# Overlapping the third layer norm's first half with the attention output projection across the ScalarE, VectorE and TensorE streams

A Trainium2 kernel in raw Bass, reviewed for correctness before it was run.

## The reference

~~~python
import numpy as np
import jax
import jax.numpy as jnp
def _softmax(x, axis=-1):
    return jax.nn.softmax(x, axis=axis)
def _gelu(x):
    return jax.nn.gelu(x, approximate=True)
def _silu(x):
    return jax.nn.silu(x)
def _sigmoid(x):
    return jax.nn.sigmoid(x)
def _layernorm(x, axis=-1, eps=1e-05):
    m = jnp.mean(x, axis=axis, keepdims=True)
    v = jnp.var(x, axis=axis, keepdims=True)
    return (x - m) / jnp.sqrt(v + eps)
def _scatter_add(tgt, idx, src, axis=0):
    return tgt.at[idx].add(src)
def _segment_sum(src, seg, n):
    return jax.ops.segment_sum(src, seg, n)
kernel_name = 'mk_macaron_d1_jaxref_r8_b28879'
def setup_inputs(seed: int=0):
    np.random.seed(seed)
    _w = jnp.asarray
    def _L0_attn_setup():
        import jax, jax.numpy as jnp
        import numpy as np
        D_MODEL = 256
        D_HEAD = 128
        N_HEADS = 16
        D_LATENT = 64
        B = 2
        S = 256
        key = jax.random.key(seed)
        ks = jax.random.split(key, 6)
        sc = 0.02
        return {'x': jax.random.normal(ks[0], (B, S, D_MODEL), jnp.float32), 'W_down': jax.random.normal(ks[1], (D_LATENT, D_MODEL), jnp.float32) * sc, 'W_uk': jax.random.normal(ks[2], (N_HEADS * D_HEAD, D_LATENT), jnp.float32) * sc, 'W_uv': jax.random.normal(ks[3], (N_HEADS * D_HEAD, D_LATENT), jnp.float32) * sc, 'W_q': jax.random.normal(ks[4], (N_HEADS * D_HEAD, D_MODEL), jnp.float32) * sc, 'W_o': jax.random.normal(ks[5], (D_MODEL, N_HEADS * D_HEAD), jnp.float32) * sc}
    _L0_attn_in = _L0_attn_setup()
    def _L0_ffn_setup():
        import jax, jax.numpy as jnp
        import numpy as np
        import math
        NUM_EXPERTS = 12
        TOP_K = 2
        CAP_FACTOR = 1.25
        key = jax.random.key(seed)
        k0, k1, k2, k3, k4 = jax.random.split(key, 5)
        B, S, H, F = (4, 512, 256, 32)
        hidden_states = jax.random.normal(k0, (B, S, H), jnp.float32)
        gate_w = jax.random.normal(k1, (NUM_EXPERTS, H), jnp.float32) * 0.02
        w1 = jax.random.normal(k2, (NUM_EXPERTS, F, H), jnp.float32) * 0.02
        w2 = jax.random.normal(k3, (NUM_EXPERTS, H, F), jnp.float32) * 0.02
        w3 = jax.random.normal(k4, (NUM_EXPERTS, F, H), jnp.float32) * 0.02
        return dict(hidden_states=hidden_states, gate_w=gate_w, w1=w1, w2=w2, w3=w3)
    _L0_ffn_in = _L0_ffn_setup()
    _d = {'L0_attn_x': _L0_attn_in['x'], 'L0_attn_W_down': _L0_attn_in['W_down'], 'L0_attn_W_uk': _L0_attn_in['W_uk'], 'L0_attn_W_uv': _L0_attn_in['W_uv'], 'L0_attn_W_q': _L0_attn_in['W_q'], 'L0_attn_W_o': _L0_attn_in['W_o'], 'L0_ffn_gate_w': _L0_ffn_in['gate_w'], 'L0_ffn_w1': _L0_ffn_in['w1'], 'L0_ffn_w2': _L0_ffn_in['w2'], 'L0_ffn_w3': _L0_ffn_in['w3']}
    _x0 = _d['L0_attn_x']
    _d['L0_attn_x'] = jax.random.normal(jax.random.fold_in(jax.random.key(seed), 1), (2, 512, 256), dtype=_x0.dtype)
    del _x0
    return _d
def reference(L0_attn_x, L0_attn_W_down, L0_attn_W_uk, L0_attn_W_uv, L0_attn_W_q, L0_attn_W_o, L0_ffn_gate_w, L0_ffn_w1, L0_ffn_w2, L0_ffn_w3):
    def _L0_attn_ref(x, W_down, W_uk, W_uv, W_q, W_o):
        import jax, jax.numpy as jnp
        import numpy as np
        D_MODEL = 256
        D_HEAD = 128
        N_HEADS = 16
        D_LATENT = 64
        B = 2
        S = 256
        b, s, _ = x.shape
        h, dh = (N_HEADS, D_HEAD)
        latents = x @ W_down.T
        keys = latents @ W_uk.T
        values = latents @ W_uv.T
        q = (x @ W_q.T).reshape(b, s, h, dh).transpose(0, 2, 1, 3)
        k = keys.reshape(b, s, h, dh).transpose(0, 2, 1, 3)
        v = values.reshape(b, s, h, dh).transpose(0, 2, 1, 3)
        scores = jnp.einsum('bhqd,bhkd->bhqk', q, k) / jnp.sqrt(jnp.float32(dh))
        causal = jnp.tril(jnp.ones((s, s), dtype=bool))
        scores = jnp.where(causal, scores, -jnp.inf)
        attn = jax.nn.softmax(scores, axis=-1)
        ctx = jnp.einsum('bhqk,bhkd->bhqd', attn, v)
        ctx = ctx.transpose(0, 2, 1, 3).reshape(b, s, h * dh)
        return ctx @ W_o.T
    def _L0_ffn_ref(hidden_states, gate_w, w1, w2, w3):
        import jax, jax.numpy as jnp
        import numpy as np
        import math
        NUM_EXPERTS = 12
        TOP_K = 2
        CAP_FACTOR = 1.25
        B, S, H = hidden_states.shape
        T = B * S
        E = gate_w.shape[0]
        cap = math.ceil(T / E * CAP_FACTOR)
        x = hidden_states.reshape(T, H)
        logits = x @ gate_w.T
        probs = jax.nn.softmax(logits, axis=-1)
        rw, sel = jax.lax.top_k(probs, TOP_K)
        rw = rw / rw.sum(axis=-1, keepdims=True)
        ar_cap = jnp.arange(cap)
        ar_flat = jnp.arange(TOP_K * T, dtype=jnp.int32)
        def per_expert(e, we1, we2, we3):
            mask = sel.T == e
            fm = mask.ravel()
            pos = jnp.cumsum(fm) - 1
            slot_idx = jnp.where(fm & (pos < cap), pos, cap)
            buf = jnp.zeros(cap + 1, jnp.int32).at[slot_idx].set(ar_flat)
            flat = buf[:cap]
            valid = ar_cap < fm.sum()
            tok = flat % T
            slot = flat // T
            xs = x[tok]
            h = jax.nn.silu(xs @ we1.T * (xs @ we3.T)) @ we2.T
            w = jnp.where(valid, rw[tok, slot], 0.0)
            return (tok, h * w[:, None])
        toks, contribs = jax.vmap(per_expert)(jnp.arange(E), w1, w2, w3)
        out = jnp.zeros((T, H), x.dtype).at[toks.ravel()].add(contribs.reshape(-1, H))
        return out.reshape(B, S, H)
    x = L0_attn_x
    x = x + 0.5 * _L0_ffn_ref(_layernorm(x, axis=-1), L0_ffn_gate_w, L0_ffn_w1, L0_ffn_w2, L0_ffn_w3)
    x = x + _L0_attn_ref(_layernorm(x, axis=-1), L0_attn_W_down, L0_attn_W_uk, L0_attn_W_uv, L0_attn_W_q, L0_attn_W_o)
    x = x + 0.5 * _L0_ffn_ref(_layernorm(x, axis=-1), L0_ffn_gate_w, L0_ffn_w1, L0_ffn_w2, L0_ffn_w3)
    return x
_drawn_inputs = setup_inputs
def setup_inputs(seed=0):
    import zlib
    import numpy as np
    out = dict(_drawn_inputs(seed))
    spreads = {}
    factors = {'L0_attn_W_down': 7.206,
     'L0_attn_W_uk': 8.0,
     'L0_attn_W_uv': 6.324,
     'L0_attn_W_q': 8.0,
     'L0_attn_W_o': 6.436,
     'L0_ffn_gate_w': 8.0,
     'L0_ffn_w1': 8.0,
     'L0_ffn_w2': 8.0,
     'L0_ffn_w3': 8.0}
    for name, (base, spread) in spreads.items():
        noise = np.random.default_rng([zlib.crc32(name.encode()), seed]).standard_normal(out[name].shape)
        drawn = base * np.exp(spread * noise) if base else spread * noise
        out[name] = jnp.asarray(drawn.astype(out[name].dtype))
    for name, factor in factors.items():
        out[name] = (out[name] * factor).astype(out[name].dtype)
    return out
~~~

## The kernel before

This version passed the check below.

Parts that the change does not touch are left out, as marked.

~~~python
import concourse.bass as bass
from concourse import mybir
from contextlib import ExitStack
def bass_macaron_moe_mla_moe(
    nc: bass.Bass,
    x_in: bass.AP,
    W_down: bass.AP,
    W_uk: bass.AP,
    W_uv: bass.AP,
    W_q: bass.AP,
    W_o: bass.AP,
    gate_w: bass.AP,
    w1: bass.AP,
    w2: bass.AP,
    w3: bass.AP,
    out: bass.AP,
):
    F32 = mybir.dt.float32
    BF16 = mybir.dt.bfloat16
    FP16 = mybir.dt.float16
    I32 = mybir.dt.int32
    ALU = mybir.AluOpType
    ACT = mybir.ActivationFunctionType
    AX = mybir.AxisListType
    P = 128
    B, SEQ, D = x_in.shape
    T = B * SEQ
    NB = T // P
    SB = SEQ // P
    DC = D // P
    HALF = T // 2
    HB = HALF // P
    E, F, _ = w1.shape
    EF = E * F
    FC = EF // P
    EPC = P // F
    CAP = -(-T * 5 // (E * 4))
    LAT = W_down.shape[0]
    H = W_uk.shape[0] // P
    NP = H // 2
    SCALE = 1.0 / float(P) ** 0.5
    EPS = 1e-5
    HUGE = 1.5e38
    HEAD_UNITS = [[(0, 2, 0), (0, 0, 3 * P)], [(0, 3, 0)], [(0, 1, 0), (1, 1, 2 * P)],
                  [(1, 2, 0), (1, 0, 3 * P)], [(1, 3, 0)]]
    HU = len(HEAD_UNITS)
    UNITS = 2 * HU
    SEQ_DONE = {2: 0, 4: 1}
    SCORE_BANK = [0, 1, 2, 0, 1, 2, 0, 1, 2, 1]
    CTX_T_BANK = [(0, 7), (1, 2)]
    OUT_BANK = [3, 4]
    HELD_BY = [-4, -1, -2, 0, 1, 2, 3, 4, 5, 7]
# ... lines 53 to 55 left out
    with ctx:
        def sb(name, shape, dt):
            return ctx.enter_context(nc.sbuf_tensor(name, shape, dt))
        def sem(name):
            return ctx.enter_context(nc.semaphore(name))
# ... lines 61 to 68 left out
        X = sb("X", [P, NB, D], F32)
# ... lines 70 to 133 left out
        bank = [ctx.enter_context(nc.psum_tensor(f"bank{i}", [P, 512], F32)) for i in range(8)]
# ... lines 135 to 196 left out
        chi_last = sem("chi_last")
        clo_last = sem("clo_last")
        cT_ps = sem("cT_ps")
        cThi_ready = sem("cThi_ready")
# ... lines 201 to 213 left out
        N_W = 2 * DC + 3
        GATE_AT = D + DC * LAT
# ... lines 216 to 222 left out
        def _(sp):
            sp.dma_start(X[:, 0:HB // 2, :], x_d[:, 0:HB // 2, :]).then_inc(ld["x0"], 16)
            sp.dma_start(w3n[:, :, :], w3.rearrange("e f d -> (e f) d").rearrange("(j p) d -> p j d", p=P)).then_inc(ld["w3"], 16)
            sp.dma_start(gaten[:, :], gate_w).then_inc(ld["gate"], 16)
# ... lines 227 to 234 left out
            sp.wait_ge(woT_hi, 8)
            with sp.Fori(0, NP) as i:
                for t in range(2):
                    sp.wait_ge(u_lo, i * 2 + (t + 1))
# ... lines 239 to 247 left out
        def _(pool):
# ... lines 249 to 287 left out
            pool.wait_ge(n_hi, 4)
            with pool.Fori(0, H - 1) as h:
                for b in range(B):
                    pool.wait_ge(ctx_free, h * B + (B + b + 1))
# ... lines 292 to 297 left out
        def _(act):
            act.dma_start(X[:, HB // 2:HB, :], x_d[:, HB // 2:HB, :]).then_inc(ld["x0"], 16)
            act.dma_start(w1n[:, :, :], w1.rearrange("e f d -> (e f) d").rearrange("(j p) d -> p j d", p=P)).then_inc(ld["w1"], 16)
            act.dma_start(X[:, HB:NB, :], x_d[:, HB:NB, :]).then_inc(ld["x1"], 16)
            def layernorm_std(i, t):
                act.wait_ge(var_ready[i], t + 1)
                half = slice(t * HB, (t + 1) * HB)
                nc.scalar.activation(std[:, half], ve[:, half], ACT.Sqrt).then_inc(std_ready[i], 1)
            def split_xT(L, t):
                for c in range(DC):
                    act.wait_ge(xT_32[L] if t else xT_ps[2 * L], DC * t + c + 1)
                    nc.scalar.copy(xT_hi[:, c, tokens(t)], xT[:, c, tokens(t)] if t else bank[6 + c][:, :]).then_inc(xThi_ready[2 * L], 1)
                if t == 0:
                    for c in range(DC):
                        nc.scalar.copy(xT[:, c, tokens(t)], bank[6 + c][:, :]).then_inc(xT_32[L], 1)
            def ffn(L):
                def copy_h1(s):
                    act.wait_ge(h_ps[L], s + 1)
                    if s >= 2:
                        act.wait_ge(z_ready[L], s - 1)
                    nc.scalar.copy(h1c[:, s % 2, :], bank[2 * (s % 2)][:, :]).then_inc(h1_ready[L], 1)
                def silu(s):
                    t, j = divmod(s, FC)
                    act.wait_ge(z_ready[L], s + 1)
                    nc.scalar.activation(g[:, j, tokens(t)], g[:, j, tokens(t)], ACT.Silu).then_inc(silu_ready[L], 1)
                def split_h(s):
                    t, j = divmod(s, FC)
                    act.wait_ge(hw_ready[L], s + 1)
                    nc.scalar.copy(hT_hi[:, j, tokens(t)], g[:, j, tokens(t)]).then_inc(hThi_ready[L], 1)
                copy_h1(0)
# ... lines 328 to 330 left out
                silu(1)
                act.wait_ge(dlt_ready[L], 1)
                nc.scalar.activation(e2[:, :], dlt[:, :], ACT.Exp).then_inc(e2_ready[L], 1)
                copy_h1(2)
# ... lines 335 to 347 left out
            for k, (src, dst) in enumerate(weight_splits()):
                act.wait_ge(w_ps, N_W if k >= N_W - 2 else k + 1)
                nc.scalar.copy(dst[0], src).then_inc(w_hi, 1)
                if k == 2 * DC - 1:
                    split_xT(0, 0)
            layernorm_std(0, 1)
            ffn(0)
            for k in range(4):
                act.wait_ge(m_ps, k + 1)
                c, hg = divmod(k, 2)
                nc.scalar.activation(Mq[0][:, c, 8 * hg:8 * hg + 8, :].rearrange("p h l -> p (h l)"), bank[4 + k][:, :],
                                     ACT.Copy, scale=SCALE).then_inc(m_hi, 1)
                if k < 2:
                    layernorm_std(1, k)
            for k in range(2 * DC):
                t, c = divmod(k, DC)
                act.wait_ge(xT_ps[1], k + 1)
                nc.scalar.copy(xT_hi[:, c, tokens(t)], bank[k][:, :]).then_inc(xThi_ready[1], 1)
            def split_woT(k):
                act.wait_ge(woT_ps, k + 1)
                nc.scalar.copy(woT[0][:, 2 * k:2 * k + 2, :].rearrange("p h d -> p (h d)"), bank[4 + k % 3][:, :]).then_inc(woT_hi, 1)
            def split_N(k):
                act.wait_ge(n_ps, k + 1)
                nc.scalar.copy(Nv[0][:, 2 * k:2 * k + 2, :].rearrange("p h d -> p (h d)"), bank[3 + k][:, :]).then_inc(n_hi, 1)
            def split_queries(i, t):
                if not isinstance(i, int):
                    act.wait_ge(u_moved[t], i * 64)
                act.wait_ge(u_ps, i * 2 + (t + 1))
                nc.scalar.copy(stage[:, 0, 0, tokens(t)], bank[7][:, :]).then_inc(u_hi, 1)
            def exponent(i, j):
                u = j % UNITS
                act.wait_ge(max_ready, i * UNITS + (j + 1))
                for n, (b, q, at) in enumerate(HEAD_UNITS[u % HU]):
                    cols = slice(at, at + P * (q + 1))
                    last = nc.scalar.activation(prob[:, u % 2, cols], bank[SCORE_BANK[u]][:, cols], ACT.Exp,
                                                bias=nmax[:, u, n:n + 1])
                last.then_inc(prob_ready, 1)
            def split(i, j):
                act.wait_ge(pT_ps, i * UNITS + (j + 1))
                nc.scalar.copy(pT_hi[:, j % 2, :], bank[3 + j % 2][:, :]).then_inc(pThi_ready, 1)
            def attention_step(i, j, queries=True):
                if not beyond(i, j + 3):
                    exponent(i, j + 3)
                if queries and j in (1, 3):
                    split_queries(i + 1, j // 2)
                if not beyond(i, j + 2):
                    split(i, j + 2)
            for k in range(3):
                split_woT(k)
            split_queries(0, 0)
            for k in range(3, 8):
                split_woT(k)
            for t in range(2):
                act.wait_ge(lat_ps, t + 1)
                nc.scalar.copy(latT_hi[:, tokens(t)], bank[t][:, :]).then_inc(lat_hi, 1)
            split_queries(0, 1)
            act.wait_ge(lat_ps, 3)
            nc.scalar.copy(lat[:, :, 0:LAT], bank[2][:, :].rearrange("p (n l) -> p n l", n=NB)).then_inc(lat_hi, 1)
            for k in range(4):
                split_N(k)
            exponent(0, 0)
            exponent(0, 1)
            split(0, 0)
            exponent(0, 2)
            split(0, 1)
            attention_step(0, 0)
            with act.Fori(0, NP - 1) as i:
                for j in range(1, UNITS + 1):
                    attention_step(i, j)
            for j in range(1, UNITS - 2):
                attention_step(NP - 1, j, queries=False)
            def split_last_context(b):
                act.wait_ge(ctx_free, (H - 1) * B + B + b + 1)
                nc.scalar.copy(c_hi[:, SB * b:SB * (b + 1), (H - 1) * LAT:H * LAT], cst[:, b, :, :]).then_inc(chi_last, 1)
            def context_hi(r, waited):
                act.wait_ge(cT_ps, waited)
                nc.scalar.copy(stage[:, r, 0, :], bank[CTX_T_BANK[r][0]][:, :].bitcast(BF16)).then_inc(cThi_ready, 1)
            split_last_context(0)
            context_hi(0, 1)
            split_last_context(1)
            with act.Fori(0, NB // 2 - 1) as i:
                context_hi(1, i * 2 + 2)
                context_hi(0, i * 2 + 3)
            context_hi(1, NB)
            layernorm_std(2, 0)
            split_xT(1, 0)
            layernorm_std(2, 1)
            ffn(1)
        @block.vector
        def _(dve):
            steps = [0]
            def link(ins):
                steps[0] += 1
                ins.then_inc(dve_step, 1)
                dve.wait_ge(dve_step, steps[0])
            def variances(i, t):
                half = range(HB * t, HB * (t + 1))
                if i == 0:
                    dve.wait_ge(ld[f"x{t}"], 16 * (2 - t))
                for n in half:
                    nc.vector.bn_stats(st[:, n, :], X[:, n, :]).then_inc(st_ready, 1)
                aggregate(i, t)
            def aggregate(i, t):
                half = range(HB * t, HB * (t + 1))
                dve.wait_ge(st_ready, NB * i + HB * (t + 1))
                for n in half:
                    last = nc.vector.bn_aggr(mv[:, n, :], st[:, n, :])
                link(last)
                nc.vector.tensor_scalar_add(ve[:, HB * t:HB * (t + 1)], mv[:, HB * t:HB * (t + 1), 1], EPS).then_inc(var_ready[i], 1)
            def normalise_tokens(i, t):
                dve.wait_ge(std_ready[i], t + 1)
                link(nc.vector.reciprocal(rstd[:, HB * t:HB * (t + 1)], std[:, HB * t:HB * (t + 1)]))
                for n in range(HB * t, HB * (t + 1)):
                    nc.vector.tensor_scalar(xn[:, n, :], X[:, n, :], mv[:, n, 0:1], rstd[:, n:n + 1],
                                            ALU.subtract, ALU.mult).then_inc(xn_ready[i], 1)
            def copy_xT(L):
                for c in range(DC):
                    dve.wait_ge(xT_ps[2 * L], DC + c + 1)
                    nc.vector.tensor_copy(xT[:, c, tokens(1)], bank[4 + c][:, :]).then_inc(xT_32[L], 1)
            def split_weights(ks):
                for k, (src, dst) in enumerate(weight_splits()):
                    if k in ks:
                        dve.wait_ge(w_hi, N_W if k >= N_W - 2 else k + 1)
                        nc.vector.tensor_tensor(dst[1], src, dst[0], ALU.subtract).then_inc(w_lo, 1)
            def over_experts(v):
                return v.unsqueeze(2).to_broadcast([P, NB, E])
            def choose(src, k):
                link(nc.vector.reduce_max(top[:, k, :], src, AX.X))
                link(nc.vector.tensor_tensor(eq[:, :, :], src, over_experts(top[:, k, :]), ALU.is_equal))
                link(nc.vector.tensor_tensor(tb[:, :, :], eq[:, :, :], rank[:, :, :], ALU.mult))
                link(nc.vector.reduce_max(tr[:, k, :], tb[:, :, :], AX.X))
                link(nc.vector.tensor_tensor(chosen[:, k, :, :], tb[:, :, :], over_experts(tr[:, k, :]), ALU.is_equal))
            def ffn(L):
                def product(s):
                    t, j = divmod(s, FC)
                    dve.wait_ge(h1_ready[L], s + 1)
                    nc.vector.tensor_tensor(g[:, j, tokens(t)], h1c[:, s % 2, :], bank[2 * (s % 2) + 1][:, :],
                                            ALU.mult).then_inc(z_ready[L], 1)
                def weigh(s):
                    t, j = divmod(s, FC)
                    dve.wait_ge(wexp_ps[L], s + 1)
                    dve.wait_ge(silu_ready[L], s + 1)
                    nc.vector.tensor_tensor(g[:, j, tokens(t)], g[:, j, tokens(t)], bank[5 + 2 * (s % 2)][:, :],
                                            ALU.mult).then_inc(hw_ready[L], 1)
                def split_h(s):
                    t, j = divmod(s, FC)
                    dve.wait_ge(hThi_ready[L], s + 1)
                    nc.vector.tensor_tensor(hT_lo[:, j, tokens(t)], g[:, j, tokens(t)], hT_hi[:, j, tokens(t)],
                                            ALU.subtract).then_inc(hTlo_dve[L], 1)
                product(0)
                product(1)
                dve.wait_ge(lg_ps[L], 1)
                link(nc.vector.tensor_copy(lg[:, :, :], bank[6][:, 0:NB * E].rearrange("p (n e) -> p n e", n=NB)))
                choose(lg[:, :, :], 0)
                link(nc.vector.tensor_scalar(cp[:, :, :], chosen[:, 0, :, :], -0.5, -2.0 * HUGE, ALU.add, ALU.mult))
                link(nc.vector.tensor_tensor(l2[:, :, :], lg[:, :, :], cp[:, :, :], ALU.min))
                choose(l2[:, :, :], 1)
                nc.vector.tensor_tensor(dlt[:, :], top[:, 1, :], top[:, 0, :], ALU.subtract).then_inc(dlt_ready[L], 1)
                dve.wait_ge(dlt_ready[L], 1)
                dve.wait_ge(e2_ready[L], 1)
                link(nc.vector.tensor_scalar_add(den[:, :], e2[:, :], 1.0))
                link(nc.vector.reciprocal(rec[:, :], den[:, :]))
                nc.vector.tensor_scalar(rw[:, 0, :], rec[:, :], 0.5, None, ALU.mult)
                link(nc.vector.scalar_tensor_tensor(out=rw[:, 1, :], in0=rec[:, :], scalar=0.5, in1=e2[:, :],
                                                    op0=ALU.mult, op1=ALU.mult))
                dve.wait_ge(pos_ps[L], 1)
# ... lines 514 to 543 left out
            variances(0, 0)
            normalise_tokens(0, 0)
            split_weights(range(2 * DC))
            variances(0, 1)
            split_weights(range(2 * DC, N_W))
            nc.vector.tensor_copy(gateT[:, :, :], bank[5][:, GATE_AT:GATE_AT + DC * E].rearrange("p (c e) -> p c e", c=DC)).then_inc(w_lo, 1)
            normalise_tokens(0, 1)
            copy_xT(0)
            dve.wait_ge(consts, 1)
# ... lines 553 to 555 left out
            for k in range(4):
# ... lines 557 to 561 left out
                if k < 2:
                    normalise_tokens(1, k)
            for k in range(2 * DC):
                t, c = divmod(k, DC)
# ... lines 566 to 581 left out
                u = j % UNITS
                dve.wait_ge(s_ps, i * UNITS + (j + 1))
                parts = HEAD_UNITS[u % HU]
                src = bank[SCORE_BANK[u]]
                if len({q for _, q, _ in parts}) == 1:
                    last = nc.vector.tensor_reduce(nmax[:, u, 0:len(parts)], src[:, :].rearrange("p (a n) -> p a n", a=len(parts)),
                                                   AX.X, ALU.max, negate=True)
                else:
                    for n, (b, q, at) in enumerate(parts):
                        last = nc.vector.tensor_reduce(nmax[:, u, n:n + 1], src[:, at:at + P * (q + 1)], AX.X, ALU.max, negate=True)
                last.then_inc(max_ready, 1)
            def split(i, j):
                dve.wait_ge(pThi_ready, i * UNITS + (j + 1))
                nc.vector.tensor_tensor(pT_lo[:, j % 2, :], bank[3 + j % 2][:, :], pT_hi[:, j % 2, :],
                                        ALU.subtract).then_inc(pTlo_ready, 1)
            def normalise(i, side, b):
                src = bank[5 + b][:, 0:SB * (LAT + 1)].rearrange("p (q l) -> p q l", q=SB)
                dve.wait_ge(ctx_ps, i * (2 * B) + (side * B + b + 1))
                nc.vector.reciprocal(rsum[:, b, :], src[:, :, LAT]).then_inc(rsum_ready, 1)
                dve.wait_ge(clo_ready, i * (2 * B) + (side * B + 1 + b))
                dve.wait_ge(rsum_ready, i * (2 * B) + (side * B + b + 1))
                nc.vector.tensor_tensor(cst[:, b, :, :], src[:, :, 0:LAT],
                                        rsum[:, b, :].unsqueeze(2).to_broadcast([P, SB, LAT]), ALU.mult).then_inc(ctx_free, 1)
            def attention_step(i, j, queries=True):
                if not beyond(i, j + 1):
                    split(i, j + 1)
                if queries and j in (1, 3):
                    split_queries(i + 1, j // 2)
                if not beyond(i, j + 4):
                    row_max(i, j + 4)
                side, unit = divmod(j - 1, HU)
                if j and unit in SEQ_DONE:
                    normalise(i, side, SEQ_DONE[unit])
            for k in range(3):
                split_woT(k)
            split_queries(0, 0)
            for k in range(3, 8):
                split_woT(k)
            for t in range(2):
                dve.wait_ge(lat_hi, t + 1)
                nc.vector.tensor_tensor(latT_lo[:, tokens(t)], bank[t][:, :], latT_hi[:, tokens(t)],
                                        ALU.subtract).then_inc(lat_lo, 1)
            split_queries(0, 1)
            dve.wait_ge(lat_hi, 3)
            nc.vector.tensor_tensor(lat[:, :, LAT + 1:2 * LAT + 1], bank[2][:, :].rearrange("p (n l) -> p n l", n=NB),
                                    lat[:, :, 0:LAT], ALU.subtract).then_inc(lat_lo, 1)
            nc.vector.memset(rsum[:, :, :], 0.0).then_inc(ctx_free, B)
            nc.vector.memset(cst[:, :, :, :], 0.0).then_inc(clo_ready, B)
            for k in range(4):
                split_N(k)
            for j in range(4):
                row_max(0, j)
            split(0, 0)
            attention_step(0, 0)
            with dve.Fori(0, NP - 1) as i:
                for j in range(1, UNITS + 1):
                    attention_step(i, j)
            for j in range(1, UNITS - 2):
                attention_step(NP - 1, j, queries=False)
            def split_last_context(b):
                dve.wait_ge(chi_last, b + 1)
                nc.vector.tensor_tensor(c_lo[:, SB * b:SB * (b + 1), (H - 1) * LAT:H * LAT], cst[:, b, :, :],
                                        c_hi[:, SB * b:SB * (b + 1), (H - 1) * LAT:H * LAT], ALU.subtract).then_inc(clo_last, b + 1)
            def context_lo(r, waited):
                dve.wait_ge(cThi_ready, waited)
                nc.vector.tensor_copy(stage[:, r, 1, :], bank[CTX_T_BANK[r][1]][:, :].bitcast(BF16)).then_inc(cTlo_ready, 1)
            def add_attention(r, n, waited):
                dve.wait_ge(attn_ps, waited)
                nc.vector.tensor_tensor(X[:, bass.ds(n, 1), :], X[:, bass.ds(n, 1), :],
                                        bank[OUT_BANK[r]][:, 0:D].unsqueeze(1), ALU.add).then_inc(x_added[1], 1)
            def statistics(n, waited):
                dve.wait_ge(x_added[1], waited)
                return nc.vector.bn_stats(st[:, bass.ds(n, 1), :].rearrange("p a s -> p (a s)"),
                                          X[:, bass.ds(n, 1), :].rearrange("p a d -> p (a d)")).then_inc(st_ready, 1)
            normalise(NP - 1, 1, 0)
            split(NP - 1, UNITS - 1)
            split_last_context(0)
            context_lo(0, 1)
            normalise(NP - 1, 1, 1)
            split_last_context(1)
            with dve.Fori(0, NB // 2 - 1) as i:
                context_lo(1, i * 2 + 2)
                add_attention(0, i * 2, i * 2 + 1)
                context_lo(0, i * 2 + 3)
                statistics(i * 2, i * 2 + 1)
                add_attention(1, i * 2 + 1, i * 2 + 2)
                statistics(i * 2 + 1, i * 2 + 2)
            context_lo(1, NB)
            aggregate(2, 0)
            add_attention(0, NB - 2, NB - 1)
            normalise_tokens(2, 0)
            add_attention(1, NB - 1, NB)
            statistics(NB - 2, NB - 1)
            statistics(NB - 1, NB)
            aggregate(2, 1)
            normalise_tokens(2, 1)
            copy_xT(1)
            ffn(1)
        @block.tensor
        def _(pe):
            mm = nc.tensor.matmul
            def split_product(dst, left, right, K, start=True, stop=True):
                terms = [(0, 0, k) for k in range(K)] + [(0, 1, k) for k in range(K)] + [(1, 0, k) for k in range(K)]
                for n, (a, b, k) in enumerate(terms):
                    last = mm(dst, left(k)[a], right(k)[b], start=start and n == 0, stop=stop and n == len(terms) - 1)
                return last
            def transpose_xn(i, t, banks):
                pe.wait_ge(xn_ready[i], HB * (t + 1))
                for c in range(DC):
                    for n in range(HB):
                        last = nc.tensor.transpose(bank[banks + c][:, blk(n)], xn[:, HB * t + n, blk(c)], ident[:, :])
                    last.then_inc(xT_ps[i], 1)
            def ffn(L):
                def hidden(s, between=()):
                    t, j = divmod(s, FC)
                    done = 0
                    between = list(between)
                    pe.wait_ge(xThi_ready[2 * L], DC * (t + 1))
                    if s >= 2:
                        pe.wait_ge(z_ready[L], s - 1)
                    for part, wparts in ((0, (0, 1)), (1, (0,))):
                        if part:
                            pe.wait_ge(xTlo_ready[2 * L], DC * (t + 1))
                        for n, wT in enumerate((w1T, w3T)):
                            for w in wparts:
                                for k in range(DC):
                                    last = mm(bank[2 * (s % 2) + n][:, :], wT[w][:, k, blk(j)], (xT_hi, xT_lo)[part][:, k, tokens(t)],
                                              start=(part == 0 and w == 0 and k == 0), stop=(part == 1 and k == DC - 1))
                                    done += 1
                                    while between and between[0][0] <= done:
                                        between.pop(0)[1]()
                    last.then_inc(h_ps[L], 1)
                def spread(s):
                    t, j = divmod(s, FC)
                    if s >= 2:
                        pe.wait_ge(hw_ready[L], s - 1)
                    mm(bank[5 + 2 * (s % 2)][:, :], sel[:, j, :], wgtT[:, tokens(t)], start=True, stop=True).then_inc(wexp_ps[L], 1)
                if L == 0:
                    pe.wait_ge(w_lo, 2 * DC)
                def logits(n):
                    if n % HB == 0:
                        pe.wait_ge(xT_32[L], DC * (n // HB + 1))
                    for c in range(DC):
                        last = mm(bank[6][:, n * E:(n + 1) * E], xT[:, c, blk(n)], gateT[:, c, :], start=(c == 0), stop=(c == DC - 1))
                    if n == NB - 1:
                        last.then_inc(lg_ps[L], 1)
                def second_half():
                    if L == 0:
                        pe.wait_ge(w_lo, N_W + 1)
                    else:
                        pe.wait_ge(x_added[1], NB)
                    transpose_xn(2 * L, 1, 4)
                hidden(0)
                hidden(1, [(6, second_half)] + [(6 + 1 + n, lambda n=n: logits(n)) for n in range(HB)])
                for n in range(HB, NB):
                    logits(n)
                def positions():
                    pe.wait_ge(dlt_ready[L], 1)
                    picks = chosen[:, :, :, :].rearrange("p s n e -> p (s n e)")
                    G = 2 * NB
                    mm(bank[5][:, 0:G * E], tri[:, :], picks, start=True, stop=False)
                    for k in range(1, G):
                        last = mm(bank[5][:, k * E:G * E], onesb[:, :], picks[:, 0:(G - k) * E], start=False, stop=(k == G - 1))
                    last.then_inc(pos_ps[L], 1)
                def transpose_weights():
                    pe.wait_ge(wgt_ready[L], 1)
                    for n in range(NB):
                        last = nc.tensor.transpose(bank[6][0:2 * E, :].bitcast(BF16)[:, blk(n)],
                                                   wgt_hl[:, n, :, :].rearrange("p a e -> p (a e)"), identb[:, :])
                    last.then_inc(wgtT_ps[L], 1)
                def spreads(*chunks):
                    pe.wait_ge(wgtT_ready[L], 1)
                    for s in chunks:
# ... lines 755 to 760 left out
                for n in range(NB):
                    t = n // HB
                    if n == 2:
                        spread(5)
# ... lines 765 to 852 left out
                    last = nc.tensor.transpose(bank[3 + j % 2][:, blk(k)], prob[:, j % 2, blk(k)], ident[:, :])
                last.then_inc(pT_ps, 1)
            def context(i, j):
                unit = j % HU
                if unit == 0 or unit == 2:
                    pe.wait_ge(ctx_free, i * (2 * B) + (j // HU * B + unit // 2 + 1))
                pe.wait_ge(pTlo_ready, i * UNITS + (j + 1))
                for b, q, at in HEAD_UNITS[unit]:
                    dst = bank[5 + b][:, q * (LAT + 1):(q + 1) * (LAT + 1)]
                    for k in range(q + 1):
                        n = SB * b + k
                        p_hi, p_lo = (p[:, j % 2, at + P * k:at + P * (k + 1)] for p in (pT_hi, pT_lo))
                        mm(dst, p_hi, lat[:, n, 0:LAT + 1], start=(k == 0), stop=False)
                        mm(dst[:, 0:LAT], p_hi, lat[:, n, LAT + 1:2 * LAT + 1], start=False, stop=False)
                        last = mm(dst, p_lo, lat[:, n, 0:LAT + 1], start=False, stop=(k == q))
                if unit in SEQ_DONE:
                    last.then_inc(ctx_ps, 1)
            def attention_step(i, j, with_queries=True):
                if not beyond(i, j + 4):
                    scores(i, j + 4)
                if with_queries and j in (1, 3):
                    queries(i + 1, j // 2)
                context(i, j)
                if not beyond(i, j + 2):
                    transposes(i, j + 2)
            for k in range(3):
                transpose_W_o(k)
            pe.wait_ge(m_lo, 4)
            pe.wait_ge(xTlo_ready[1], DC)
            queries(0, 0)
            for k in range(3, 8):
                transpose_W_o(k)
            for t in range(2):
                pe.wait_ge(xTlo_ready[1], DC * (t + 1))
                split_product(bank[t][:, :],
                              lambda k: [w[:, k, :, :].rearrange("p r l -> p (r l)") for w in wdT],
                              lambda k: [xT_hi[:, k, tokens(t)], xT_lo[:, k, tokens(t)]], DC).then_inc(lat_ps, 1)
            queries(0, 1)
            for n in range(NB):
                last = split_product(bank[2][:, LAT * n:LAT * (n + 1)],
                                     lambda k: [xT_hi[:, k, blk(n)], xT_lo[:, k, blk(n)]],
                                     lambda k: [w[:, k, 0, :] for w in wdT], DC)
            last.then_inc(lat_ps, 1)
            pe.wait_ge(wuv_lo, 1)
            for k in range(4):
                pe.wait_ge(woT_lo, (2, 7, 8, 8)[k])
                for h in range(4):
                    side = h % 2
                    last = split_product(bank[3 + k][LAT * side:LAT * (side + 1), D * (h // 2):D * (h // 2 + 1)],
                                         lambda _: [w[:, 4 * k + h, :] for w in wuv_hl],
                                         lambda _: [w[:, 4 * k + h, :] for w in woT], 1)
                last.then_inc(n_ps, 1)
            pe.wait_ge(lat_lo, 3)
            for j in range(3):
                scores(0, j)
            pe.wait_ge(n_lo, 4)
            transposes(0, 0)
            scores(0, 3)
            transposes(0, 1)
            attention_step(0, 0)
            with pe.Fori(0, NP - 1) as i:
                for j in range(1, UNITS + 1):
                    attention_step(i, j)
            for j in range(1, UNITS - 1):
                attention_step(NP - 1, j, with_queries=False)
            def transpose_context(r, n):
                for part, src in enumerate((c_hi, c_lo)):
                    for k in range(NP):
                        last = nc.tensor.transpose(bank[CTX_T_BANK[r][part]][:, :].bitcast(BF16)[:, blk(k)], src[:, n, blk(k)], identb[:, :])
                last.then_inc(cT_ps, 1)
            def project(r, waited):
                pe.wait_ge(cTlo_ready, waited)
                split_product(bank[OUT_BANK[r]][:, 0:D],
                              lambda k: [stage[:, r, part, blk(k)] for part in range(2)],
                              lambda k: [m[:, k, :] for m in Nv], NP).then_inc(attn_ps, 1)
            pe.wait_ge(clo_ready, B * (H - 1) + 1)
            pe.wait_ge(clo_last, 1)
            transpose_context(0, 0)
            attention_step(NP - 1, UNITS - 1, with_queries=False)
            pe.wait_ge(clo_ready, B * H)
            with pe.Fori(0, NB // 2 - 1) as i:
                pe.wait_ge(clo_last, i + 1)
                transpose_context(1, i * 2 + 1)
                project(0, i * 2 + 1)
                transpose_context(0, i * 2 + 2)
                project(1, i * 2 + 2)
            transpose_context(1, NB - 1)
            project(0, NB - 1)
            project(1, NB)
            transpose_xn(2, 0, 6)
            ffn(1)
_INS = ['L0_attn_x', 'L0_attn_W_down', 'L0_attn_W_uk', 'L0_attn_W_uv', 'L0_attn_W_q', 'L0_attn_W_o',
        'L0_ffn_gate_w', 'L0_ffn_w1', 'L0_ffn_w2', 'L0_ffn_w3']
_OUTS = [((2, 512, 256), 'float32')]
def kernel(**inputs):
    import numpy as _np
    import concourse.bacc as _bacc
    from concourse import mybir as _mybir
    from concourse.bass_utils import run_bass_kernel_spmd as _run
    nc = _bacc.Bacc("TRN2", target_bir_lowering=False, num_devices=1)
    arrays, args = {}, []
    for name in _INS:
        a = _np.ascontiguousarray(inputs[name])
        arrays[f"in_{name}_dram"] = a
        args.append(nc.dram_tensor(f"in_{name}_dram", a.shape, _mybir.dt.from_np(a.dtype), kind="ExternalInput").ap())
    for i, (shape, dtype) in enumerate(_OUTS):
        dt = _mybir.dt.from_np(_np.dtype(dtype))
        args.append(nc.dram_tensor(f"out_{i}_dram", shape, dt, kind="ExternalOutput").ap())
    bass_macaron_moe_mla_moe(nc, *args)
    r = _run(nc, [arrays], core_ids=[0])
    got = tuple(r.results[0][f"out_{i}_dram"] for i in range(len(_OUTS)))
    return got[0]
~~~

## The change

The attention tail transposes each token block's context, projects it and adds it to `X`, and normalised the first four blocks for the second MoE only after seven of the eight adds. The rewrite splits the block loop at `HB`, so the statistics, square root and normalisation of blocks 0 to 3 run while blocks 4 to 7 are still being projected. The first half's `transpose_xn(2, 0, 6)` moves ahead of the last projection, which lets TensorE use the time it would spend waiting for the last context copy.

~~~diff
--- before.py
+++ after.py
@@ -424,13 +424,14 @@
                 nc.scalar.copy(stage[:, r, 0, :], bank[CTX_T_BANK[r][0]][:, :].bitcast(BF16)).then_inc(cThi_ready, 1)
             split_last_context(0)
             context_hi(0, 1)
             split_last_context(1)
-            with act.Fori(0, NB // 2 - 1) as i:
+            with act.Fori(0, HB // 2) as i:
                 context_hi(1, i * 2 + 2)
                 context_hi(0, i * 2 + 3)
-            context_hi(1, NB)
             layernorm_std(2, 0)
+            for n in range(HB + 1, NB):
+                context_hi(n % 2, n + 1)
             split_xT(1, 0)
             layernorm_std(2, 1)
             ffn(1)
         @block.vector
@@ -658,21 +659,25 @@
             split_last_context(0)
             context_lo(0, 1)
             normalise(NP - 1, 1, 1)
             split_last_context(1)
-            with dve.Fori(0, NB // 2 - 1) as i:
+            def two_blocks(i):
                 context_lo(1, i * 2 + 2)
                 add_attention(0, i * 2, i * 2 + 1)
                 context_lo(0, i * 2 + 3)
                 statistics(i * 2, i * 2 + 1)
                 add_attention(1, i * 2 + 1, i * 2 + 2)
                 statistics(i * 2 + 1, i * 2 + 2)
+            with dve.Fori(0, HB // 2) as i:
+                two_blocks(i)
+            aggregate(2, 0)
+            for i in range(HB // 2, NB // 2 - 1):
+                two_blocks(i)
+            normalise_tokens(2, 0)
             context_lo(1, NB)
-            aggregate(2, 0)
             add_attention(0, NB - 2, NB - 1)
-            normalise_tokens(2, 0)
+            statistics(NB - 2, NB - 1)
             add_attention(1, NB - 1, NB)
-            statistics(NB - 2, NB - 1)
             statistics(NB - 1, NB)
             aggregate(2, 1)
             normalise_tokens(2, 1)
             copy_xT(1)
@@ -929,18 +934,22 @@
             pe.wait_ge(clo_last, 1)
             transpose_context(0, 0)
             attention_step(NP - 1, UNITS - 1, with_queries=False)
             pe.wait_ge(clo_ready, B * H)
-            with pe.Fori(0, NB // 2 - 1) as i:
-                pe.wait_ge(clo_last, i + 1)
+            def two_blocks(i):
                 transpose_context(1, i * 2 + 1)
                 project(0, i * 2 + 1)
                 transpose_context(0, i * 2 + 2)
                 project(1, i * 2 + 2)
+            with pe.Fori(0, HB // 2) as i:
+                pe.wait_ge(clo_last, i + 1)
+                two_blocks(i)
+            for i in range(HB // 2, NB // 2 - 1):
+                two_blocks(i)
             transpose_context(1, NB - 1)
             project(0, NB - 1)
+            transpose_xn(2, 0, 6)
             project(1, NB)
-            transpose_xn(2, 0, 6)
             ffn(1)
 _INS = ['L0_attn_x', 'L0_attn_W_down', 'L0_attn_W_uk', 'L0_attn_W_uv', 'L0_attn_W_q', 'L0_attn_W_o',
         'L0_ffn_gate_w', 'L0_ffn_w1', 'L0_ffn_w2', 'L0_ffn_w3']
 _OUTS = [((2, 512, 256), 'float32')]
~~~

## The check

The check is the build for the chip, then a run in the instruction-level simulator with its race detector on. The run must end, and the outputs must be finite and agree with the reference within bounds. The ways it can end:

A. it passes
B. a data race: two accesses to the same memory (SBUF, PSUM or DRAM) that nothing orders, a PSUM bank conflict among them
C. a semaphore race: a wait that different increments can meet, or an increment or clear that is not ordered with a wait and can change what the wait sees
D. deadlock or hang: instructions wait on each other for ever, whether the build finds the cycle, the simulator stops, or the run times out
E. NaN or inf turns up in an output or on the way
F. wrong values: finite, but they differ from the reference by more than the check allows
G. a read of memory that was never written or still holds another tile's data, or an access out of bounds
H. the build refuses the kernel: no space, an operand or instruction that the hardware rules do not allow, or a check of the builder such as low-precision accumulation
I. the chip stops the program with an error

## The review, before the run

Sizes: `NB` = 8, `HB` = 4, `DC` = 2, `FC` = 3. The new loops make 2 trips, and the third pair of blocks is unrolled.

**Counts**
- ScalarE: `context_hi` waits on `cT_ps` for 1, then 2 to 5 in the loop, then 6, 7, 8. This matches eight `transpose_context` calls, and `n % 2` gives r = 1, 0, 1.
- VectorE: `context_lo` waits for 1 to 8 in order. `add_attention` waits `attn_ps` 1 to 8. `aggregate(2, 0)` waits `st_ready` 16 + 4 and `aggregate(2, 1)` waits 24. All are reached.
- `clo_last` goes 0, 1, 3. The trip i = 1 waits for 2, which only the second increment meets. It comes before `transpose_context(0, 4)`, the first use of the second sequence. Dropping the old wait for 3 is harmless.

**Deadlock**
- ScalarE stops at `layernorm_std(2, 0)` after `context_hi(0, 5)`. VectorE needs only `cThi_ready` 5 and `attn_ps` 4 to reach `aggregate(2, 0)`, and both come from the loops.
- TensorE stops at `transpose_xn(2, 0, 6)` until `xn_ready[2]` is 4. VectorE needs `attn_ps` 6, `cThi_ready` 7 and `std_ready[2]` 1 by then, all issued earlier.
- `project(1, 8)` then waits for `context_lo(1, 8)`, which follows `normalise_tokens(2, 0)`. There is no cycle.

**Buffers found safe**
- Bank 7: `transpose_xn` overwrites what `context_lo(0, 7)` reads, but `project(0, NB - 1)` has already waited `cTlo_ready` 7.
- Banks 0 and 1: `hidden(0)` waits `xThi_ready[2]`, and ScalarE makes those copies after `context_hi(1, 8)`.
- Bank 2: covered by `cTlo_ready` 8 in `project(1, NB)`.
- Bank 4: `second_half` waits `x_added[1]` for 8 before `transpose_xn(2, 1, 4)`.
- Reuse of banks 3 and 4 between projections holds: each `context_lo` that frees the next `project` follows the matching `add_attention` on VectorE.
- `X`, `st` and `mv` on VectorE are covered by `x_added`, `st_ready` and `link`. Indices with Python integers were already used in the old tail.

**Least trusted: bank 3 at entry to `ffn(1)`**

`OUT_BANK = [3, 4]`, so `add_attention(0, NB - 2, NB - 1)` reads bank 3. In `ffn(1)`, `hidden(1)` writes `bank[2 * (s % 2) + n]`, which is banks 2 and 3. Matmuls 1 to 4 go to bank 2, and matmul 5 starts bank 3.

Before the change, VectorE ran `add_attention(0, NB - 2, ...)` and then `normalise_tokens(2, 0)`. The `xn_ready[2]` wait in `transpose_xn(2, 0, 6)` therefore also proved that bank 3 had been read.

After the change, `normalise_tokens(2, 0)` comes first, then `context_lo(1, NB)`, then that add. TensorE's waits before matmul 5 now prove less:
- `xn_ready[2]` 4 precedes the add.
- `cTlo_ready` 8 in `project(1, NB)` comes from `context_lo(1, NB)`, also before the add.
- `xThi_ready[2]` 2 comes from ScalarE's `split_xT(1, 0)`, which runs before `layernorm_std(2, 1)` and so knows nothing later of VectorE.
- `xTlo_ready[2]` 2 is not produced in any VectorE code shown. It appears to be GpSimd's split of the same `xT`, and would inherit only those facts.
- `hidden(1)` has no `z_ready` wait, because s < 2.

The `x_added[1]` wait sits in `second_half`, inserted at `(6, second_half)`, after matmuls 5 and 6 have been issued to bank 3. The VectorE read and the TensorE write of bank 3 therefore have no ordering. The PSUM page of the Trainium skill says that a TensorE write and a VectorE read of one bank and quadrant must be kept apart by semaphore.

In time the add should finish well before `hidden(1)`, so values would probably come out right. A detector that follows semaphores should still report it. The remaining doubt is an omitted GpSimd wait that covers it.

**Numerics**: the operations and operands are unchanged, only reordered.

Chances: A 17%, B 74%, C 3%, D 2%, E 0.5%, F 1.5%, G 1%, H 0.5%, I 0.5%.

Forecast: B

## The result

The version failed with a data race.

~~~text
PsumBankConflict: PSUM bank conflict (core 0): PE WRITE(bank3) and the earlier DVE READ(bank3) both use PSUM bank 3, partitions 0-31, and nothing orders them: the earlier instruction is DVE instruction #444 and engine PE is only synchronized with DVE instructions through #443. Two engines may not access one 2048-byte PSUM bank within the same 32-partition quadrant at the same time, reads included and whether or not their bytes overlap (here partitions 0-127 on DVE and 0-127 on PE): the bank is one single-ported RAM per partition and the hardware does not arbitrate. On trn2 the NEFF runs to completion and NRT reports TRAINIUM_NC_ERROR_TYPE_PSUM_COLLISION (NRT_EXEC_COMPLETED_WITH_ERR, code 1004), a colliding read can return corrupted data and a colliding Activation or DVE write is mostly dropped; measured for every pairing of a PE write, an Activation read or write and a DVE read or write in one block, clean across quadrants and across banks. Order the two with a semaphore wait, or put them on different banks. (neuron-cc's scheduler fences such pairs, in a pass concourse does not run; Tile serializes the accesses to each PSUM bank.)
Prior Instruction I-1126 : DVE TensorTensor wait:S[attn_ps]>=7 out=[dt.float32@X_set+1536:[[2048, 128], [1, 256]]] in=[dt.float32@X_set+1536:[[2048, 128], [1, 256]], dt.float32@bank3_set:[[512, 128], [1, 256]]] op=AluOpType.add  update:S[x_added1]++1
Current Instruction I-2897 :  PE Matmult out=[dt.float32@bank3_set:[[512, 128], [1, 512]]] in=[dt.float16@xT_hi_set:[[2048, 128], [1, 512]], dt.bfloat16@w3T_hi_set+128:[[768, 128], [1, 128]]] start_tensor_calc=True stop_tensor_calc=False tile_size=(128, 128) tile_position=(0, 0) 
~~~

## The repair

A later version passed the same check. Against the failing version:

~~~diff
--- before.py
+++ after.py
@@ -943,18 +943,19 @@
             with pe.Fori(0, HB // 2) as i:
                 pe.wait_ge(clo_last, i + 1)
                 two_blocks(i)
             for i in range(HB // 2, NB // 2 - 1):
                 two_blocks(i)
             transpose_context(1, NB - 1)
             project(0, NB - 1)
             transpose_xn(2, 0, 6)
             project(1, NB)
+            pe.wait_ge(x_added[1], NB - 1)
             ffn(1)
 _INS = ['L0_attn_x', 'L0_attn_W_down', 'L0_attn_W_uk', 'L0_attn_W_uv', 'L0_attn_W_q', 'L0_attn_W_o',
         'L0_ffn_gate_w', 'L0_ffn_w1', 'L0_ffn_w2', 'L0_ffn_w3']
 _OUTS = [((2, 512, 256), 'float32')]
 def kernel(**inputs):
     import numpy as _np
     import concourse.bacc as _bacc
     from concourse import mybir as _mybir
     from concourse.bass_utils import run_bass_kernel_spmd as _run
~~~

## Why

**The two accesses.** The tool names a VectorE read of bank 3 and a TensorE write of bank 3.

- The read waits `S[attn_ps]>=7` and writes `X_set+1536`. Each block is 256 elements wide, so 1536 is block 6. With `NB` = 8 this is `add_attention(0, NB - 2, NB - 1)`, which reads `bank[OUT_BANK[0]]`, bank 3.
- The write takes `xT_hi` at offset 0 and `w3T_hi` at offset 128, with `start_tensor_calc=True`. That is `j` = 1, `k` = 0 and the first tokens, so it belongs to `hidden(1)`. There `bank[2 * (s % 2) + n]` with `s` = 1 and `n` = 1 is bank 3. Four matmuls into bank 2 come first, so this is the fifth.

**How the order was lost.** In the version before, VectorE ran `add_attention(0, NB - 2, NB - 1)` and then `normalise_tokens(2, 0)`. TensorE's `pe.wait_ge(xn_ready[i], HB * (t + 1))` in `transpose_xn(2, 0, 6)` therefore also proved that bank 3 had been read. No line stated that dependence.

The change makes the VectorE order `normalise_tokens(2, 0)`, `context_lo(1, NB)`, `add_attention(0, NB - 2, NB - 1)`. The `xn_ready[2]` wait now proves nothing about the add. The latest VectorE work that TensorE knows of is `context_lo(1, NB)`, through the `cTlo_ready` wait for 8 in `project(1, NB)`. That copy stands directly before the add, which fits the message: the add is #444 and TensorE is synchronised through #443.

Nothing nearer helps. `hidden(1)` skips the `z_ready` wait because `s` < 2. The wait for `x_added[1]` is in `second_half`, queued as `(6, second_half)`, so it is issued only after two matmuls have already gone to bank 3.

**Which edits matter.** The VectorE reorder alone is enough. If `transpose_xn(2, 0, 6)` were put back after `project(1, NB)`, the `xn_ready[2]` and `cTlo_ready` waits would still prove only VectorE work before the add (not run). The loop splits on ScalarE and TensorE and the dropped `clo_last` wait for 3 have nothing to do with the conflict.

**The repair.** It is one line, `pe.wait_ge(x_added[1], NB - 1)`, before `ffn(1)`. The seventh `add_attention` raises `x_added[1]` to 7, and that instruction is the reader itself, so the wait is met only when the read has completed. The eighth add cannot have taken its place, because `statistics(NB - 2, NB - 1)` waits for 7 before it.

The line creates a real order between reader and writer; it does not merely quiet the check. It adds no cycle: the add waits for `attn_ps` 7 from `project(0, NB - 1)`, which TensorE issues earlier, and it stands directly after `context_lo(1, NB)`, which `project(1, NB)` has already waited for. The wait also holds back `hidden(0)`, which uses banks 0 and 1 and did not need it. Bank 4 still relies on the wait for `NB` in `second_half`.

**Not settled.** The run shows missing order, not that the two accesses overlapped in time or that any value was wrong. The repaired version passed the whole check, so the check finds no second fault in the reordered tail.

## On a chip

It can do harm, if the two accesses overlap in time. The PSUM page of the Trainium skill says the hardware does not arbitrate a TensorE write against a VectorE read of one bank and quadrant: the run ends with status 1004 and the read can return wrong data, here into `X`. Whether they would overlap is not shown; the rest of `project(1, NB)`, all of `hidden(0)` and four matmuls lie between, which makes it unlikely but guarantees nothing.

## The review in hindsight

The review forecast B and named the bank, both instructions and the cause. The deciding step was asking what each TensorE wait still proves after the reorder: "The `xn_ready[2]` wait in `transpose_xn(2, 0, 6)` therefore also proved that bank 3 had been read", followed by the list of waits that "now prove less".

Two counts made it firm. The first found that matmul 5 of `hidden(1)` is the first to touch bank 3. The second found that `second_half`, which carries the `x_added[1]` wait, comes only after matmul 6. Taking that wait as a guard for the whole of `ffn(1)` would have hidden the fault.

The one doubt it kept was a wait in the omitted GpSimd code, reaching TensorE through `xTlo_ready[2]`. The message closes it: TensorE was synchronised with VectorE only through #443. The expectation that values would probably come out right was not tested by this run.

## What to carry to other kernels

When work on one engine is moved past a semaphore increment, list everything that the increment used to prove for its waiters, not only the data it is named after. Here `xn_ready` had also been standing in for "bank 3 has been read".
For each PSUM bank that the next phase writes, find the last read or write by each other engine, and a wait that this instruction itself, or a later compute instruction or explicit drain of the same engine (not a bare nop), satisfies when it completes. Count that the wait is issued before the first write, because one placed inside an interleaved group may come a few matmuls late.
